# A change to a kernel

A Trainium2 kernel in raw Bass. Each change is traced through the code before it is run; then its result is given, and at the end why.

## The inputs

From the reference program:

~~~python
kernel_name = 'mk_prb_d1_jaxref_r8_89fa24'
~~~

The reference program's inputs, by name, type and shape:

~~~text
L0_attn_hidden_states: float32 [2, 1024, 512]
L0_attn_Wq: float32 [512, 4096]
L0_attn_bq: float32 [4096]
L0_attn_Wk: float32 [512, 1024]
L0_attn_bk: float32 [1024]
L0_attn_Wv: float32 [512, 1024]
L0_attn_bv: float32 [1024]
L0_attn_Wo: float32 [4096, 512]
L0_attn_bo: float32 [512]
L0_ffn_W_base: float32 [512, 512]
L0_ffn_b_base: float32 [512]
L0_ffn_W_gate: float32 [8, 512]
L0_ffn_W_thr: float32 [1, 512]
L0_ffn_b_thr: float32 [1]
L0_ffn_A: float32 [8, 16, 512]
L0_ffn_B: float32 [8, 512, 16]
~~~

## The kernel

This version passes the check below. Parts that the changes do not touch are left out, as marked.

~~~python
import concourse.bass as bass
from concourse import mybir
from contextlib import ExitStack
B, S, HID = 2, 1024, 512
H, GROUPS, D = 32, 8, 128
RH = H // GROUPS
E, R = 8, 16
P = 128
KT = HID // P
ST = S // P
CH = 512
TC = CH // P
SLOTS = TC + ST
# ... lines 14 to 20 stand in the diff
MAX_THR = 1.0 / 8.0
SCALING = 2.0
UNITS = 2 * RH + 2
PRE_UNITS = 4
def chunk_block(s):
# ... lines 26 to 29 left out
def score_tile(s):
    if s < 3:
        return False, TC + 1 + s
    if 7 <= s < 11:
        return True, s - 7
    if s == 11:
        return True, TC
# ... lines 37 to 43 stand in the diff
    if r == 1 and has_next and s in (5, 7):
        found.append(("vproj", 2 + s // 7))
    if r == RH - 1 and has_next and s == 10:
        found.append(("vturn", 2))
    if r >= 2 or has_prev:
        slots = OUT_SLOTS[r]
        if s in slots:
            found.append(("out", 0 if r >= 2 else -1,
                          (len(OUT_SLOTS[r - 1]) if r % 2 else 0) + slots.index(s)))
    return found
def proj_target(j):
    ahead, j = divmod(j, UNITS)
    if j < PRE_UNITS:
        return ("k", "q")[j % 2], j // 2, ahead * RH
    return "q", j % 2, (j - PRE_UNITS) // 2 + 1 + ahead * RH
def build(nc, x, wq, wk, wv, wo, bqkv, bo, wbase, bbase, wgate, bthr, badapt, tables, rinv_row, out):
# ... lines 60 to 64 left out
    with ctx:
        def sb(name, shape, dt=f32):
            return ctx.enter_context(nc.sbuf_tensor(name, shape, dt))
        def sem(name):
            return ctx.enter_context(nc.semaphore(name))
        HI, LO = 0, 1
        xnT = sb("xnT", [P, 2, KT, S], f32r)
        kT = sb("kT", [P, 2, S], f32r)
        qT = sb("qT", [P, 2, S], f32r)
        v = sb("v", [P, 2, ST, D], f32r)
        ctxT = sb("ctxT", [P, 2, RH, S], f32r)
        acc = sb("acc", [P, ST, HID])
        prob = sb("prob", [P, TC * CH + TC * S])
        probT = sb("probT", [P, LAG, 2, CH], f32r)
# ... lines 79 to 81 left out
        wv_parts = sb("wv_parts", [P, 2, KT, D], f32r)
# ... lines 83 to 86 left out
        biased = sb("biased", [P, 2, CH])
        rotated = sb("rotated", [P, 2, CH])
        crossed = sb("crossed", [P, 2, CH])
        vT = sb("vT", [P, S])
        rinv_wide = sb("rinv_wide", [P, 2, CH])
        normed = sb("normed", [P, CH])
        cos_sin = sb("cos_sin", [P, 2, S])
# ... lines 94 to 97 left out
        bias = sb("bias", [P, GROUPS * NB + 3])
        bias_now = sb("bias_now", [P, NB])
        neg_max = sb("neg_max", [P, ST])
        row_sum = sb("row_sum", [P, ST])
        rinv = sb("rinv", [P, ST])
        stats = sb("stats", [P, ST, 6])
        moments = sb("moments", [P, 6, ST])
        rstd = sb("rstd", [P, 4, ST])
# ... lines 106 to 110 left out
        def prob_tile(i):
            if i < TC:
                return prob[:, i * CH:(i + 1) * CH]
            at = TC * CH + (i - TC) * S
            return prob[:, at:at + S]
        ffn = ctxT[:, :, :, :].rearrange("p a r s -> p (a r s)")
        wb_parts = ffn[:, 0:2 * KT * HID].rearrange("p (a k n) -> p a k n", a=2, k=KT)
        at = 2 * KT * HID
        wg_parts = ffn[:, at:at + 2 * KT * NGATE].rearrange("p (a k n) -> p a k n", a=2, k=KT)
        at += 2 * KT * NGATE
        ba_parts = ffn[:, at:at + 2 * HID].rearrange("p (a n) -> p a n", a=2)
        gated_parts = v[:, :, 0, :]
        wb_raw = prob[:, 0:KT * HID].rearrange("p (k n) -> p k n", k=KT)
        at = KT * HID
        wg_raw = prob[:, at:at + KT * NGATE].rearrange("p (k n) -> p k n", k=KT)
        at += KT * NGATE
        ba_raw = prob[:, at:at + HID]
# ... lines 128 to 132 left out
        gated = vT[:, 0:2 * P].rearrange("p (a n) -> p a n", a=2)
        scores = ctx.enter_context(nc.psum_tensor("scores", [P, 4, CH], f32))
        turned = ctx.enter_context(nc.psum_tensor("turned", [P, LAG, CH], f32))
        attended = ctx.enter_context(nc.psum_tensor("attended", [P, CH], f32))
        shared = ctx.enter_context(nc.psum_tensor("shared", [P, CH], f32))
        def score_bank(i):
            if i < TC:
# ... lines 140 to 150 stand in the diff
        var_ready = sem("var_ready")
        rstd_ready = sem("rstd_ready")
        stat_step = sem("stat_step")
        sqrt_done = sem("sqrt_done")
        xn_ready = sem("xn_ready")
# ... lines 156 to 171 left out
        wq_split, wk_split, wv_split, wo_split = (sem("wq_split"), sem("wk_split"),
                                                  sem("wv_split"), sem("wo_split"))
# ... lines 174 to 176 left out
        block_turned = sem("block_turned")
# ... lines 178 to 193 left out
        proj_lo = sem("proj_lo")
        v_done = sem("v_done")
        v_biased = sem("v_biased")
        v_turned = sem("v_turned")
        v_hi = sem("v_hi")
# ... lines 199 to 206 stand in the diff
            return G * (RH * SLOTS) + (r * SLOTS + s)
        def chunk_no(G, r, c):
            return G * (2 * RH) + (2 * r + c)
        def head_no(G, r):
            return G * RH + r
# ... lines 212 to 215 left out
        def out_no(G, p, t):
            return G * (2 * ST) + (p * ST + t)
        def wait_shared_bank(eng, G, unit):
            kind = unit[0]
            if kind == "proj":
                eng.wait_ge(proj_biased, unit_no(G, unit[1]) + 1)
            elif kind == "vproj":
                eng.wait_ge(v_biased, v_no(G, unit[1]) + 1)
            elif kind == "vturn":
# ... lines 225 to 240 stand in the diff
                    sp.wait_ge(wq_split, head_no(G, r) * 2)
                sp.dma_start(wq_raw[:, :, :], wq[bass.ds(g * RH + r, 1), :, :, :]
                             .rearrange("o p k d -> (o p) k d")).then_inc(wq_in, 16)
            def load_k(g, G, ahead):
                if ahead:
                    sp.wait_ge(wk_split, (G + ahead) * 2)
                sp.dma_start(wk_raw[:, :, :], wk[bass.ds(g + ahead, 1), :, :, :]
                             .rearrange("o p k d -> (o p) k d")).then_inc(wk_in, 16)
            def load_v(g, G, ahead):
                if ahead:
                    sp.wait_ge(wv_split, (G + ahead) * 2)
                sp.dma_start(wv_raw[:, :, :], wv[bass.ds(g + ahead, 1), :, :, :]
                             .rearrange("o p k d -> (o p) k d")).then_inc(wv_in, 16)
            def load_o(g, G, p, first=False):
                if not first:
# ... lines 256 to 261 stand in the diff
                sp.dma_start(rinv_row[c, :, :], rinv[:, c * TC:(c + 1) * TC]).then_inc(rinv_out, 16)
# ... lines 263 to 274 stand in the diff
                G0 = b * GROUPS
                load_k(0, G0, 0)
                load_v(0, G0, 0)
                load_q(0, G0, 0, True)
                load_q(0, G0, 1)
# ... lines 280 to 291 left out
                        if r == 0 or r < RH - 1 and has_next:
                            load_q(g, G, r + 3)
                group(0, G0, False, True)
                with sp.Fori(1, GROUPS - 1) as g:
# ... lines 296 to 307 stand in the diff
                zeros = zero[:, 0:1]
                for _ in raw.shape[2:]:
                    zeros = zeros.unsqueeze(2)
                pool.tensor_tensor(hi, raw, zeros.to_broadcast(list(raw.shape)), ALU.add)\
                    .then_inc(done, 1)
                pool.wait_ge(done, count + 1)
                pool.tensor_tensor(lo, raw, hi.bitcast(f32), ALU.subtract).then_inc(done, 1)
            def split_q(G, r):
# ... lines 316 to 319 left out
                split(wq_parts[:, HI, :, :], wq_parts[:, LO, :, :], wq_raw[:, :, :],
                      wq_split, head_no(G, r) * 2)
            def split_k(G, ahead):
# ... lines 323 to 325 left out
                split(wk_parts[:, HI, :, :], wk_parts[:, LO, :, :], wk_raw[:, :, :],
                      wk_split, (G + ahead) * 2)
            def split_v(G, ahead):
# ... lines 329 to 331 left out
                split(wv_parts[:, HI, :, :], wv_parts[:, LO, :, :], wv_raw[:, :, :],
                      wv_split, (G + ahead) * 2)
            def split_o(G, p, has_prev):
                pool.wait_ge(wo_in, (G * 2 + (p + 1)) * 16)
                if has_prev:
                    pool.wait_ge(out_done, out_no(G, p - 1, 0))
                split(wo_parts[:, p, HI, :, :], wo_parts[:, p, LO, :, :], wo_raw[:, :, :],
                      wo_split, (G * 2 + p) * 2)
            def rotate(G, j):
# ... lines 341 to 345 left out
                pool.tensor_tensor(rotated[:, a, :], biased[:, a, :],
                                   cos_sin[:, 0, c * CH:(c + 1) * CH], ALU.mult)\
                    .then_inc(proj_cos, 1)
            def rotated_low(G, j):
                what, c, _ = proj_target(j)
                to = (qT if what == "q" else kT)[:, :, c * CH:(c + 1) * CH]
                pool.wait_ge(proj_hi, unit_no(G, j) + 1)
                pool.tensor_tensor(to[:, LO, :], rotated[:, j % 2, :], to[:, HI, :].bitcast(f32),
                                   ALU.subtract).then_inc(proj_lo, 1)
            def ctx_low(G, r, c):
                to = ctxT[:, :, r % RH, c * CH:(c + 1) * CH]
                pool.wait_ge(ctx_hi, chunk_no(G, r, c) + 1)
                pool.tensor_tensor(to[:, LO, :], normed[:, :], to[:, HI, :].bitcast(f32),
                                   ALU.subtract).then_inc(ctx_lo, 1)
            def group(G, has_prev, has_next):
                for r in range(RH):
                    for s in range(SLOTS):
# ... lines 363 to 366 left out
                        for u in units_of(r, s - PART_LAG, has_prev, has_next):
                            if u[0] == "proj":
                                rotated_low(G, u[1])
                        for u in units_of(r, s, has_prev, has_next):
                            if u[0] == "proj":
# ... lines 372 to 378 left out
                        if s == 10 and r == 2 and has_next:
                            split_k(G, 1)
                        if s == 2 and r == 2:
                            split_o(G, 1, has_prev)
# ... lines 383 to 397 stand in the diff
                split_q(G0, 1)
                group(G0, False, True)
                with pool.Fori(1, GROUPS - 1) as g:
# ... lines 401 to 407 stand in the diff
                return act.activation(to, source, ACT.Copy)
            def exponentials(G, r, i, first):
                n = (i + 1) * P
                c = i // TC
                act.wait_ge(max_ready, tile_no(G, r, i) + 1)
                if not first:
                    act.wait_ge(block_turned, slot_no(G, r - 1, i if c == 0 else TC + i) + 1)
                    if i % TC == 0:
                        act.wait_ge(rinv_ready, chunk_no(G, r - 1, c) + 1)
                act.activation(prob_tile(i)[:, 0:n], score_bank(i)[:, 0:n], ACT.Exp,
                               bias=neg_max[:, i:i + 1], accum_out=row_sum[:, i:i + 1])\
                   .then_inc(exp_done, 1)
            def block_high(G, r, s, first):
                a, at = s % 2, block_start(s)
                act.wait_ge(block_turned, slot_no(G, r, s) + 1)
                if not first or s >= LAG:
                    act.wait_ge(block_used, slot_no(G, r, s - LAG) + 1)
                copy(probT[:, a, HI, at:CH], turned[:, a, at:CH]).then_inc(block_hi, 1)
            def projected(G, j):
                what, _, r = proj_target(j)
                if j < PRE_UNITS:
                    column = bias[:, GROUPS * NB + (what == "k"):GROUPS * NB + 1 + (what == "k")]
                else:
                    column = bias_now[:, r - 1:r] if what == "q" else bias_now[:, RH:RH + 1]
                    act.wait_ge(bias_moved, G + 1)
                act.wait_ge(proj_done, unit_no(G, j) + 1)
# ... lines 434 to 440 stand in the diff
                to = (qT if what == "q" else kT)[:, HI, c * CH:(c + 1) * CH]
                act.wait_ge(proj_rotated, unit_no(G, j) + 1)
                if j >= PRE_UNITS:
                    i = TC - 1 if what == "q" and c == 0 else ST - 1
                    act.wait_ge(scored, tile_no(G, r - 1, i) + 1)
                copy(to, rotated[:, j % 2, :]).then_inc(proj_hi, 1)
            def v_projected(G, k):
                c = k % 2
                act.wait_ge(v_done, v_no(G, k) + 1)
# ... lines 450 to 456 stand in the diff
            def v_high(G, k, has_prev):
                u = k % 2
                act.wait_ge(v_turned, v_no(G, k) + 1)
# ... lines 460 to 466 stand in the diff
                    act.wait_ge(out_done, out_no(G, r // 2 - 1, 0))
                copy(ctxT[:, HI, r % RH, c * CH:(c + 1) * CH], normed[:, :]).then_inc(ctx_hi, 1)
            def group(G, g, has_prev, has_next):
                for r in range(RH):
                    first = not r and not has_prev
                    for s in range(SLOTS):
# ... lines 473 to 484 left out
                        for u in units_of(r, s, has_prev, has_next):
                            if u[0] == "proj":
                                projected(G, u[1])
                            if u[0] == "vproj":
                                v_projected(G, u[1])
                            if u[0] == "vturn":
                                v_high(G, u[1], has_prev)
                        for u in units_of(r, s - PART_LAG, has_prev, has_next):
                            if u[0] == "proj":
# ... lines 494 to 506 stand in the diff
                        act.wait_ge(x_turned, T + 1)
# ... lines 508 to 513 stand in the diff
                            act.wait_ge(moe_done, T - 2)
                        copy(gated_parts[:, HI, :], shared[:, 0:P]).then_inc(gated_hi, 1)
                    if 1 <= k <= ST:
                        bank = scores[:, 2 + (k - 1) % 2, :]
                        act.wait_ge(gate_max, T)
                        act.activation(gate[:, 0, :], bank[:, E * R:E * R + E], ACT.Exp,
                                       bias=thr[:, 0:1], accum_out=thr[:, 1:2])\
                           .then_inc(gate_exp, 1)
# ... lines 522 to 527 stand in the diff
                projected(G0, 2)
                rotated_high(G0, 1)
                projected(G0, 3)
                rotated_high(G0, 2)
                v_projected(G0, 0)
# ... lines 533 to 535 left out
                move_bias(0)
                for i in range(TC + 1):
                    exponentials(G0, 0, i, True)
                group(G0, 0, False, True)
                with act.Fori(1, GROUPS - 1) as g:
# ... lines 541 to 547 stand in the diff
                dve.wait_ge(scored, tile_no(G, r, i) + 1)
                dve.reduce_max(neg_max[:, i:i + 1], score_bank(i)[:, 0:(i + 1) * P], AX.X,
                               negate=True).then_inc(max_ready, 1)
            def inverse(G, r, c, first):
                dve.wait_ge(exp_done, tile_no(G, r, TC * c + TC - 1) + 1)
# ... lines 553 to 556 left out
            def block_low(G, r, s):
                a, at = s % 2, block_start(s)
                dve.wait_ge(block_hi, slot_no(G, r, s) + 1)
                dve.tensor_tensor(probT[:, a, LO, at:CH], turned[:, a, at:CH],
                                  probT[:, a, HI, at:CH].bitcast(f32), ALU.subtract)\
                   .then_inc(block_lo, 1)
            def cross(G, j):
# ... lines 564 to 569 left out
                for to, of in ((0, half), (half, 0)):
                    dve.tensor_tensor(crossed[to:to + half, a, :], biased[of:of + half, a, :],
                                      cos_sin[of:of + half, 1, c * CH:(c + 1) * CH], ALU.mult)\
# ... lines 573 to 575 left out
                dve.wait_ge(proj_cos, n + 1)
                dve.wait_ge(proj_sin, n * 2 + 2)
                dve.tensor_tensor(rotated[:, a, :], rotated[:, a, :], crossed[:, a, :], ALU.add)\
                   .then_inc(proj_rotated, 1)
            def v_low(G, k):
# ... lines 581 to 587 stand in the diff
                dve.wait_ge(block_used, slot_no(G, r, TC - 1 if c == 0 else SLOTS - 1) + 1)
                dve.wait_ge(rinv_in, (n + 1) * 16)
                if not first:
                    dve.wait_ge(ctx_lo, n)
                dve.tensor_tensor(normed[:, :].rearrange("p (t q) -> p t q", t=TC),
                                  attended[:, :].rearrange("p (t q) -> p t q", t=TC),
# ... lines 594 to 596 left out
            def add_out(G, p, t):
                dve.wait_ge(out_done, out_no(G, p, t) + 1)
                dve.wait_ge(out_added, out_no(G, p - 1, t) + 1)
                dve.tensor_tensor(acc[:, t, :], acc[:, t, :], shared[:, :], ALU.add)\
                   .then_inc(out_added, 1)
            def add_out_first(G, t):
                dve.wait_ge(out_done, out_no(G, 0, t) + 1)
                dve.tensor_tensor(acc[:, t, :], acc[:, t, :], shared[:, :], ALU.add)\
                   .then_inc(out_added, 1)
            def group(G, has_prev, has_next):
                for r in range(RH):
                    first = not r and not has_prev
                    for s in range(SLOTS):
# ... lines 610 to 616 left out
                        for u in units_of(r, s - 2, has_prev, has_next):
                            if u[0] == "proj":
# ... lines 619 to 623 left out
                        for u in units_of(r, s - 1, has_prev, has_next):
                            if u[0] == "proj":
                                cross(G, u[1])
                        for u in units_of(r, s, has_prev, has_next):
                            if u[0] == "vturn":
                                v_low(G, u[1])
                            if u[0] == "out":
                                if has_prev:
# ... lines 632 to 638 stand in the diff
               .then_inc(const_ok, 1)
            with dve.Fori(0, B) as b:
# ... lines 641 to 649 stand in the diff
                    even, odd = stats[:, four, 0:3], stats[:, four, 3:6]
                    dve.tensor_tensor(moments[:, 0, four], even[:, :, 1], odd[:, :, 1], ALU.add)
                    dve.tensor_tensor(moments[:, 1, four], even[:, :, 1], odd[:, :, 1],
                                      ALU.subtract)
                    chained(dve.tensor_tensor(moments[:, 2, four], even[:, :, 2], odd[:, :, 2],
                                              ALU.add), stat_step, b * 14 + (7 * h + 2))
                    dve.tensor_scalar(moments[:, 3, four], moments[:, 0, four], 0.5, None,
                                      ALU.mult)
                    dve.tensor_tensor(moments[:, 4, four], moments[:, 1, four],
                                      moments[:, 1, four], ALU.mult)
                    chained(dve.tensor_scalar(moments[:, 5, four], moments[:, 2, four],
                                              1.0 / HID, EPS, ALU.mult, ALU.add),
                            stat_step, b * 14 + (7 * h + 3))
                    chained(dve.scalar_tensor_tensor(rstd[:, 0, four], moments[:, 4, four], 0.25,
                                                     moments[:, 5, four], ALU.mult, ALU.add),
                            var_ready, b * 2 + (h + 1))
                    dve.wait_ge(sqrt_done, b * 2 + (h + 1))
                    chained(dve.reciprocal(rstd[:, 2, four], rstd[:, 1, four]),
                            stat_step, b * 14 + (7 * h + 4))
                    chained(dve.tensor_tensor(rstd[:, 3, four], rstd[:, 2, four],
                                              rstd[:, 2, four], ALU.mult),
                            stat_step, b * 14 + (7 * h + 5))
                    chained(dve.tensor_tensor(rstd[:, 3, four], rstd[:, 3, four],
                                              rstd[:, 0, four], ALU.mult),
                            stat_step, b * 14 + (7 * h + 6))
                    chained(dve.tensor_scalar(rstd[:, 3, four], rstd[:, 3, four], -0.5, 1.5,
                                              ALU.mult, ALU.add),
                            stat_step, b * 14 + (7 * h + 7))
                    chained(dve.tensor_tensor(rstd[:, 2, four], rstd[:, 2, four],
                                              rstd[:, 3, four], ALU.mult),
                            rstd_ready, b * 2 + (h + 1))
                def normalised(t):
                    T = b * ST + t
                    if t >= 2:
                        dve.wait_ge(x_turned, T - 1)
                    dve.tensor_scalar(xn[:, t % 2, :], acc[:, t, :], moments[:, 3, t:t + 1],
                                      rstd[:, 2, t:t + 1], ALU.subtract, ALU.mult)\
                       .then_inc(xn_ready, 1)
                def gating(t):
                    T = b * ST + t
                    bank = scores[:, 2 + t % 2, :]
# ... lines 691 to 693 left out
                    dve.reduce_max(thr[:, 0:1], bank[:, E * R:E * R + E], AX.X, negate=True)\
# ... lines 695 to 700 left out
                    step(dve.tensor_scalar(gate[:, 1, :], gate[:, 0, :], thr[:, 3:4], thr[:, 6:7],
                                           ALU.mult, ALU.subtract), 4)
# ... lines 703 to 707 left out
                    chained(dve.tensor_scalar(gate[:, 3, :], gate[:, 2, :], thr[:, 9:10], SCALING,
                                              ALU.mult, ALU.mult), weight_step, T * 2 + 2)
                    if t >= 2:
                        dve.wait_ge(gated_turned, T - 1)
                    dve.tensor_tensor(gated[:, t % 2, :].rearrange("p (e r) -> p e r", e=E),
# ... lines 713 to 719 stand in the diff
                    if k + 1 < ST:
                        normalised(k + 1)
                    if k < ST:
                        dve.wait_ge(x_hi, T + 1)
                        part = xnT[:, :, :, k * P:(k + 1) * P]
                        dve.tensor_tensor(part[:, LO, :, :],
# ... lines 726 to 731 stand in the diff
                                          gated_parts[:, HI, :].bitcast(f32), ALU.subtract)\
                           .then_inc(gated_lo, 1)
                    if 1 <= k <= ST:
# ... lines 735 to 740 stand in the diff
                        dve.wait_ge(moe_done, T - 1)
                        dve.wait_ge(bias_added, T - 1)
# ... lines 743 to 748 stand in the diff
                v_low(G0, 0)
                for i in range(TC + 1):
                    row_max(G0, 0, i)
                dve.wait_ge(ffn_added, b * ST + ST)
                group(G0, False, True)
                with dve.Fori(1, GROUPS - 1) as g:
                    group(b * GROUPS + g, True, True)
                last = G0 + (GROUPS - 1)
                group(last, True, False)
# ... lines 758 to 764 stand in the diff
                for n, (a, c) in enumerate(((HI, HI), (HI, LO), (LO, HI))):
                    mm = pe.matmul(to, lhs[a], rhs[c], start=first and n == 0,
                                   stop=last and n == 2)
                return mm
            def parts(t, *at):
                return t[(slice(None), HI, *at)], t[(slice(None), LO, *at)]
            def score(G, r, i, first):
# ... lines 772 to 780 left out
                bank = score_bank(i)
                q = parts(qT, slice(i * P, (i + 1) * P))
                n = (i + 1) * P
                for at in range(0, n, CH):
                    to = min(at + CH, n)
                    diagonal = to == n
                    mm = product(bank[:, at:to], q, parts(kT, slice(at, to)), last=not diagonal)
                    if diagonal:
                        mm = pe.matmul(bank[:, n - P:n], ident_b[:, :], mask_b[:, :],
                                       start=False, stop=True)
                mm.then_inc(scored, 1)
            def turn_block(G, r, s, first):
# ... lines 793 to 797 left out
                for i in range(block_start(s) // P, TC):
                    mm = pe.matmul(turned[:, s % 2, i * P:(i + 1) * P],
                                   prob_tile(TC * c + i)[:, j * P:(j + 1) * P], ident[:, :],
                                   is_transpose=True)
                mm.then_inc(block_turned, 1)
            def attend(G, r, s, first):
# ... lines 804 to 808 left out
                pe.wait_ge(block_lo, slot_no(G, r, s) + 1)
                at = block_start(s)
                product(attended[:, at:CH], parts(v, j),
                        (probT[:, s % 2, HI, at:CH], probT[:, s % 2, LO, at:CH]),
# ... lines 813 to 818 stand in the diff
                else:
# ... lines 820 to 842 stand in the diff
            def project_out(G, p, t):
                pe.wait_ge(ctx_lo, chunk_no(G, 2 * p + 1, t // TC) + 1)
                pe.wait_ge(wo_split, G * 4 + (2 * p + 2))
                for h in range(2):
                    r = (2 * p + h) % RH
                    mm = product(shared[:, :], parts(ctxT, r, slice(t * P, (t + 1) * P)),
                                 (wo_parts[:, p % 2, HI, h, :], wo_parts[:, p % 2, LO, h, :]),
                                 first=h == 0, last=h == 1)
                mm.then_inc(out_done, 1)
            def unit(G, u):
                if u[0] == "proj":
                    project(G, u[1])
                elif u[0] == "vproj":
                    project_v(G, u[1])
                elif u[0] == "vturn":
# ... lines 858 to 860 left out
            def group(G, has_prev, has_next):
                previous = ("out", -2, ST - 1) if has_prev else ("vturn", 0)
                for r in range(RH):
                    first = not r and not has_prev
                    for s in range(SLOTS):
# ... lines 866 to 870 left out
                        elif not first:
                            attend(G, r - 1, s - LAG + SLOTS, False)
# ... lines 873 to 882 left out
            with pe.Fori(0, B) as b:
                for k in range(ST + 2):
                    T = b * ST + k
                    if k < ST:
# ... lines 887 to 889 left out
                        for i in range(KT):
                            mm = pe.matmul(turned[:, k % 2, i * P:(i + 1) * P],
                                           xn[:, k % 2, i * P:(i + 1) * P], ident[:, :],
                                           is_transpose=True)
                        mm.then_inc(x_turned, 1)
                    if k >= 2:
                        pe.wait_ge(gated_ready, T - 1)
                        if k > 2:
                            pe.wait_ge(gated_lo, T - 2)
                        pe.matmul(shared[:, 0:P], gated[:, k % 2, :], ident[:, :],
                                  is_transpose=True).then_inc(gated_turned, 1)
# ... lines 901 to 907 stand in the diff
                            pe.wait_ge(gated_ready, T - 2)
                        for i in range(KT):
                            mm = product(scores[:, 2 + t % 2, 0:NGATE], parts(xnT, i, tile),
# ... lines 911 to 922 stand in the diff
                                (gated_parts[:, HI, :], gated_parts[:, LO, :]),
                                (ba_parts[:, HI, :], ba_parts[:, LO, :]),
# ... lines 925 to 938 stand in the diff
                    score(G0, 0, i, True)
                group(G0, False, True)
                with pe.Fori(1, GROUPS - 1) as g:
                    group(b * GROUPS + g, True, True)
                last = G0 + (GROUPS - 1)
                previous = group(last, True, False)
                for s in (SLOTS - 2, SLOTS - 1):
                    attend(last, RH - 1, s, False)
                for t in range(ST):
# ... lines 948 to 954 stand in the diff
    inv_freq = (1.0 / np.power(np.float32(10000.0),
                               np.arange(half, dtype=np.float32) / np.float32(half))).astype(np.float32)
    angle = (np.arange(S, dtype=np.float32)[None, :] * inv_freq[:, None]).astype(np.float32)
    scale = float(D) ** -0.25
    cos = np.cos(angle.astype(np.float64)) * scale
    sin = np.sin(angle.astype(np.float64)) * scale
    tables = np.zeros((P, 2 * S + 2 * P), np.float32)
    tables[:half, 0:S] = tables[half:, 0:S] = cos
    tables[:half, S:2 * S] = sin
    tables[half:, S:2 * S] = -sin
    tables[:, 2 * S:2 * S + P] = np.eye(P)
    tables[:, 2 * S + P:] = np.where(np.tril(np.ones((P, P), bool)), 0.0, -1e30)
    return tables
def kernel(**inputs):
# ... lines 969 to 978 left out
    for g in range(GROUPS):
        n = (g + 1) % GROUPS
        bias_rows += [bq[g * RH + 1], bq[g * RH + 2], bq[g * RH + 3], bq[n * RH], bk[n], bv[n]]
    bias_rows += [bq[0], bk[0], bv[0]]
    arrays = {
        "in_x": a["L0_attn_hidden_states"],
        "in_wq": by_rows(a["L0_attn_Wq"], H),
        "in_wk": by_rows(a["L0_attn_Wk"], GROUPS),
        "in_wv": by_rows(a["L0_attn_Wv"], GROUPS),
        "in_wo": a["L0_attn_Wo"].reshape(H, D, HID),
# ... lines 989 to 1000 left out
    args = [nc.dram_tensor(n, v.shape, f32, kind="ExternalInput").ap() for n, v in arrays.items()]
    args.append(nc.dram_tensor("rinv_row", (2, P, TC), f32, kind="Internal").ap())
    args.append(nc.dram_tensor("out", (B, S, HID), f32, kind="ExternalOutput").ap())
    build(nc, *args)
    return run_bass_kernel_spmd(nc, [arrays], core_ids=[0]).results[0]["out"]
~~~

## The check

Each version is built for the chip and then run in the instruction-level simulator with its race detector on. The run must end, and the outputs must be finite and agree with the reference within bounds. A version can fail by a data race, a semaphore race, a deadlock, NaN or inf, wrong values, a read of memory that it has not written, or a refusal by the build. The simulator fills memory that was never written with NaN and refuses most reads of bytes that still belong to an earlier tile.

## Change 1, to the kernel above

~~~diff
--- before.py
+++ after.py
@@ -14,7 +14,7 @@
 LAG = 2
 PART_LAG = 2
 PROJ_SLOTS = ((1, 3), (1, 3), (1, 3), (0, 1, 3, 5))
-OUT_SLOTS = ((0, 6, 8, 9, 10, 11), (9, 11), (0, 6, 8, 9, 10, 11), (8, 11))
+OUT_SLOTS = ((0, 4, 8, 9, 10, 11), (9, 11), (0, 4, 6, 8, 9, 11), (7, 11))
 NGATE = E * R + E + 2
 NB = RH + 2
 EPS = 1e-5
@@ -37,7 +37,7 @@
     return None
 def units_of(r, s, has_prev, has_next):
     found = []
-    if r == 0 and s == 4:
+    if r == 0 and s == 6:
         found.append(("vturn", 1))
     if (r < RH - 1 or has_next) and s in PROJ_SLOTS[r]:
         found.append(("proj", PRE_UNITS + 2 * r + PROJ_SLOTS[r].index(s)))
@@ -140,11 +140,18 @@
                 return scores[:, i, :]
             b = 2 * (i % 2)
             return scores[:, b:b + 2, :].rearrange("p b n -> p (b n)")
+        def unit_bank(kind, n):
+            if (kind, n) in (("proj", 1), ("proj", 3), ("vproj", 1)):
+                return attended[:, :]
+            return shared[:, :]
         const_in = sem("const_in")
+        table_in = sem("table_in")
+        loads_over = sem("loads_over")
         const_ok = sem("const_ok")
         zero_ok = sem("zero_ok")
         x_in = [sem(f"x_in{i}") for i in range(2)]
-        ffn_in = sem("ffn_in")
+        wb_in, wg_in, ffn_in = sem("wb_in"), sem("wg_in"), sem("ffn_in")
+        ffn_hi = sem("ffn_hi")
         ffn_split = sem("ffn_split")
         bias_ok = sem("bias_ok")
         bias_added = sem("bias_added")
@@ -199,8 +206,7 @@
         v_lo = sem("v_lo")
         out_done = sem("out_done")
         out_added = sem("out_added")
-        stored = sem("stored")
-        batch_over = sem("batch_over")
+        stored = [sem(f"stored{i}") for i in range(2)]
         def tile_no(G, r, i):
             return G * (RH * ST) + (r * ST + i)
         def slot_no(G, r, s):
@@ -225,16 +231,11 @@
                 eng.wait_ge(v_lo, v_no(G, unit[1]) + 1)
             else:
                 eng.wait_ge(out_added, out_no(G, unit[1], unit[2]) + 1)
-        def wait_batch_stored(eng, b):
-            eng.wait_ge(batch_over, b + 1)
         block = ctx.enter_context(nc.Block())
         @block.sync
         def _(sp):
-            sp.dma_start(cos_sin[:, :, :], tables[:, 0:2 * S].rearrange("p (a s) -> p a s", a=2))\
-              .then_inc(const_in, 16)
             sp.dma_start(ident[:, :], tables[:, 2 * S:2 * S + P]).then_inc(const_in, 16)
             sp.dma_start(mask[:, :], tables[:, 2 * S + P:2 * S + 2 * P]).then_inc(const_in, 16)
-            sp.dma_start(bias[:, :], bqkv).then_inc(const_in, 16)
             sp.dma_start(bthr_wide[:, :], bthr.partition_broadcast(P)).then_inc(const_in, 16)
             def load_q(g, G, r, first=False):
                 if not first:
@@ -256,6 +257,9 @@
                     sp.wait_ge(wo_split, (G * 2 + p) * 2)
                 sp.dma_start(wo_raw[:, :, :], wo[bass.ds(g * RH + 2 * p, 2), :, :]
                              .rearrange("h d n -> d h n")).then_inc(wo_in, 16)
+            def load_x(b, t):
+                sp.dma_start(acc[:, t, :], x[bass.ds(b, 1), t * P:(t + 1) * P, :]
+                             .rearrange("o p n -> (o p) n")).then_inc(x_in[t // TC], 16)
             def spread_rinv(G, r, c):
                 n = chunk_no(G, r, c)
                 sp.wait_ge(rinv_ready, n + 1)
@@ -263,12 +267,15 @@
                 sp.wait_ge(rinv_out, G * (2 * RH * 16) + (2 * r + c + 1) * 16)
                 sp.dma_start(rinv_wide[:, c, :], rinv_row[c, :, :].rearrange("p t -> (p t)")
                              .partition_broadcast(P)).then_inc(rinv_in, 16)
+            sp.sem_inc(stored[1], 1)
             with sp.Fori(0, B) as b:
-                for t in range(ST):
-                    sp.dma_start(acc[:, t, :], x[bass.ds(b, 1), t * P:(t + 1) * P, :]
-                                 .rearrange("o p n -> (o p) n")).then_inc(x_in[t // 4], 16)
-                sp.dma_start(wb_raw, wbase).then_inc(ffn_in, 16)
-                sp.dma_start(wg_raw, wgate).then_inc(ffn_in, 16)
+                for t in range(TC):
+                    load_x(b, t)
+                sp.dma_start(wg_raw, wgate).then_inc(wg_in, 16)
+                sp.dma_start(wb_raw, wbase).then_inc(wb_in, 16)
+                sp.wait_ge(stored[1], b * (TC * 16) + 1)
+                for t in range(TC, ST):
+                    load_x(b, t)
                 sp.dma_start(ba_raw, badapt).then_inc(ffn_in, 16)
                 sp.dma_start(bias_sum, bbase.partition_broadcast(P)).then_inc(ffn_in, 16)
                 sp.dma_start(bias_o, bo.partition_broadcast(P)).then_inc(ffn_in, 16)
@@ -296,12 +303,9 @@
                     group(g, b * GROUPS + g, True, True)
                 last = GROUPS - 1
                 group(last, G0 + last, True, False)
-                for t in range(ST):
-                    sp.wait_ge(out_added, b * (2 * GROUPS * ST) + ((2 * GROUPS - 1) * ST + t + 1))
-                    sp.dma_start(out[bass.ds(b, 1), t * P:(t + 1) * P, :]
-                                 .rearrange("o p n -> (o p) n"), acc[:, t, :]).then_inc(stored, 16)
-                sp.wait_ge(stored, b * (16 * ST) + 16 * ST)
-                sp.sem_inc(batch_over, 1)
+                sp.wait_ge(stored[0], b * (TC * 16) + TC * 16)
+                sp.sem_inc(loads_over, 1)
+            sp.wait_ge(stored[1], B * TC * 16 + 1)
         @block.gpsimd
         def _(pool):
             def split(hi, lo, raw, done, count):
@@ -383,15 +387,19 @@
             pool.memset(zero[:, :], 0.0).then_inc(zero_ok, 1)
             pool.wait_ge(zero_ok, 1)
             with pool.Fori(0, B) as b:
-                pool.wait_ge(ffn_in, b * (16 * 5) + 16 * 5)
-                split(wb_parts[:, HI, :, :], wb_parts[:, LO, :, :], wb_raw, ffn_split, b * 6)
-                split(wg_parts[:, HI, :, :], wg_parts[:, LO, :, :], wg_raw, ffn_split, b * 6 + 2)
-                split(ba_parts[:, HI, :], ba_parts[:, LO, :], ba_raw, ffn_split, b * 6 + 4)
+                for n, (hi, lo, raw) in enumerate((
+                        (wg_parts[:, HI, :, :], wg_parts[:, LO, :, :], wg_raw),
+                        (wb_parts[:, HI, :, :], wb_parts[:, LO, :, :], wb_raw),
+                        (ba_parts[:, HI, :], ba_parts[:, LO, :], ba_raw))):
+                    pool.wait_ge(ffn_hi, b * 3 + (n + 1))
+                    pool.tensor_tensor(lo, raw, hi.bitcast(f32), ALU.subtract)\
+                        .then_inc(ffn_split, 1)
                 pool.tensor_tensor(bias_sum, bias_sum, bias_o, ALU.add).then_inc(bias_ok, 1)
                 G0 = b * GROUPS
                 split_k(G0, 0)
                 split_q(G0, 0)
                 split_v(G0, 0)
+                pool.wait_ge(table_in, 16 * 2)
                 for j in range(PRE_UNITS):
                     rotate(G0, j)
                     rotated_low(G0, j)
@@ -401,7 +409,7 @@
                     group(b * GROUPS + g, True, True)
                 group(G0 + (GROUPS - 1), True, False)
                 ctx_low(G0 + (GROUPS - 1), RH - 1, 1)
-                wait_batch_stored(pool, b)
+                pool.wait_ge(out_done, b * (2 * GROUPS * ST) + 2 * GROUPS * ST)
         @block.scalar
         def _(act):
             def copy(to, source):
@@ -434,7 +442,7 @@
                 if j >= 2:
                     act.wait_ge(proj_cos, unit_no(G, j - 1))
                     act.wait_ge(proj_sin, unit_no(G, j - 1) * 2)
-                act.activation(biased[:, j % 2, :], shared[:, :], ACT.Identity,
+                act.activation(biased[:, j % 2, :], unit_bank("proj", j), ACT.Identity,
                                bias=column).then_inc(proj_biased, 1)
             def rotated_high(G, j):
                 what, c, r = proj_target(j)
@@ -450,7 +458,7 @@
                 if k >= 2:
                     act.wait_ge(v_turned, v_no(G, k - 2) + 1)
                 column = bias_now[:, RH + 1:RH + 2] if k >= 2 else bias[:, GROUPS * NB + 2:]
-                act.activation(vT[:, c * CH:(c + 1) * CH], shared[:, :], ACT.Identity,
+                act.activation(vT[:, c * CH:(c + 1) * CH], unit_bank("vproj", k), ACT.Identity,
                                bias=column).then_inc(v_biased, 1)
             def move_bias(g):
                 copy(bias_now[:, :], bias[:, bass.ds(g * NB, NB)]).then_inc(bias_moved, 1)
@@ -460,7 +468,7 @@
                 if k > 1 or has_prev:
                     act.wait_ge(block_used, slot_no(G, (k // 2) * RH - 1, TC + TC * u + TC - 1) + 1)
                 copy(v[:, HI, TC * u:TC * (u + 1), :].rearrange("p t d -> p (t d)"),
-                     shared[:, :]).then_inc(v_hi, 1)
+                     unit_bank("vturn", k)).then_inc(v_hi, 1)
             def ctx_high(G, r, c, has_prev):
                 act.wait_ge(ctx_normed, chunk_no(G, r, c) + 1)
                 if c == 0 and r % 2 == 0 and has_prev:
@@ -494,13 +502,20 @@
                                 rotated_high(G, u[1])
                         if r == RH - 1 and s == SLOTS - 2 and has_next:
                             move_bias(g + 1)
+            def square_root(b, h):
+                act.wait_ge(var_ready, b * 2 + (h + 1))
+                act.activation(rstd[:, 1, TC * h:TC * h + TC], rstd[:, 0, TC * h:TC * h + TC],
+                               ACT.Sqrt).then_inc(sqrt_done, 1)
+            act.wait_ge(x_in[1], TC * 16)
+            act.dma_start(cos_sin[:, :, :], tables[:, 0:2 * S].rearrange("p (a s) -> p a s", a=2))\
+               .then_inc(table_in, 16)
+            act.dma_start(bias[:, :], bqkv).then_inc(table_in, 16)
             with act.Fori(0, B) as b:
-                if True:
-                    for h in range(2):
-                        act.wait_ge(var_ready, b * 2 + (h + 1))
-                        act.activation(rstd[:, 1, 4 * h:4 * h + 4], rstd[:, 0, 4 * h:4 * h + 4],
-                                       ACT.Sqrt).then_inc(sqrt_done, 1)
-                act.wait_ge(const_in, 16 * 5)
+                act.wait_ge(wg_in, b * 16 + 16)
+                copy(wg_parts[:, HI, :, :], wg_raw).then_inc(ffn_hi, 1)
+                square_root(b, 0)
+                act.wait_ge(wb_in, b * 16 + 16)
+                copy(wb_parts[:, HI, :, :], wb_raw).then_inc(ffn_hi, 1)
                 for k in range(ST + 2):
                     T = b * ST + k
                     if k < ST:
@@ -508,6 +523,10 @@
                         copy(xnT[:, HI, :, k * P:(k + 1) * P],
                              turned[:, k % 2, :].rearrange("p (k s) -> p k s", k=KT))\
                             .then_inc(x_hi, 1)
+                    if k == 1:
+                        square_root(b, 1)
+                        act.wait_ge(ffn_in, b * (16 * 3) + 16 * 3)
+                        copy(ba_parts[:, HI, :], ba_raw).then_inc(ffn_hi, 1)
                     if k >= 2:
                         act.wait_ge(gated_turned, T - 1)
                         if k > 2:
@@ -522,6 +541,7 @@
                         act.activation(thr[:, 2:3], bank[:, E * R + E:E * R + E + 1], ACT.Exp,
                                        bias=neg_bthr[:, 0:1], scale=-1.0).then_inc(gate_exp, 1)
                 G0 = b * GROUPS
+                act.wait_ge(table_in, 16 * 2)
                 projected(G0, 0)
                 projected(G0, 1)
                 rotated_high(G0, 0)
@@ -541,7 +561,11 @@
                     group(b * GROUPS + g, g, True, True)
                 group(G0 + (GROUPS - 1), GROUPS - 1, True, False)
                 ctx_high(G0 + (GROUPS - 1), RH - 1, 1, True)
-                wait_batch_stored(act, b)
+                for t in range(ST):
+                    act.wait_ge(out_added, out_no(G0 + (GROUPS - 1), 1, t) + 1)
+                    act.dma_start(out[bass.ds(b, 1), t * P:(t + 1) * P, :]
+                                  .rearrange("o p n -> (o p) n"), acc[:, t, :])\
+                       .then_inc(stored[t // TC], 16)
         @block.vector
         def _(dve):
             def row_max(G, r, i):
@@ -581,7 +605,7 @@
                 u = k % 2
                 dve.wait_ge(v_hi, v_no(G, k) + 1)
                 to = v[:, :, TC * u:TC * (u + 1), :].rearrange("p a t d -> p a (t d)")
-                dve.tensor_tensor(to[:, LO, :], shared[:, :], to[:, HI, :].bitcast(f32),
+                dve.tensor_tensor(to[:, LO, :], unit_bank("vturn", k), to[:, HI, :].bitcast(f32),
                                   ALU.subtract).then_inc(v_lo, 1)
             def normalise(G, r, c, first=False):
                 n = chunk_no(G, r, c)
@@ -632,7 +656,7 @@
                                     add_out(G, u[1], u[2])
                                 else:
                                     add_out_first(G, u[2])
-            dve.wait_ge(const_in, 16 * 5)
+            dve.wait_ge(const_in, 16 * 3)
             dve.tensor_copy(ident_b[:, :], ident[:, :]).then_inc(const_ok, 1)
             dve.tensor_copy(mask_b[:, :], mask[:, :]).then_inc(const_ok, 1)
             dve.tensor_scalar(neg_bthr[:, 0:1], bthr_wide[:, :], -1.0, None, ALU.mult)\
@@ -641,9 +665,9 @@
                 def chained(instruction, done, count):
                     instruction.then_inc(done, 1)
                     dve.wait_ge(done, count)
-                for h in range(2):
-                    four = slice(4 * h, 4 * h + 4)
-                    dve.wait_ge(x_in[h], b * 64 + 64)
+                def statistics(h):
+                    four = slice(TC * h, TC * h + TC)
+                    dve.wait_ge(x_in[h], b * (TC * 16) + TC * 16)
                     for t in range(4 * h, 4 * h + 4):
                         last = dve.bn_stats(stats[:, t, :], acc[:, t, :])
                     chained(last, stat_step, b * 14 + (7 * h + 1))
@@ -713,7 +737,7 @@
                                       bank[:, 0:E * R].rearrange("p (e r) -> p e r", e=E),
                                       gate[:, 3, :].unsqueeze(2).to_broadcast([P, E, R]),
                                       ALU.mult).then_inc(gated_ready, 1)
-                dve.wait_ge(bias_ok, b + 1)
+                statistics(0)
                 normalised(0)
                 for k in range(ST + 2):
                     T = b * ST + k
@@ -726,6 +750,8 @@
                                           turned[:, k % 2, :].rearrange("p (k s) -> p k s", k=KT),
                                           part[:, HI, :, :].bitcast(f32), ALU.subtract)\
                            .then_inc(x_lo, 1)
+                    if k == 1:
+                        statistics(1)
                     if k >= 2:
                         dve.wait_ge(gated_hi, T - 1)
                         dve.tensor_tensor(gated_parts[:, LO, :], shared[:, 0:P],
@@ -735,6 +761,8 @@
                         gating(k - 1)
                     if k >= 2:
                         t = k - 2
+                        if t == 0:
+                            dve.wait_ge(bias_ok, b + 1)
                         dve.wait_ge(xn_ready, T - 1)
                         dve.tensor_tensor(acc[:, t, :], acc[:, t, :], bias_sum, ALU.add)\
                            .then_inc(bias_added, 1)
@@ -743,6 +771,7 @@
                         dve.tensor_tensor(acc[:, t, :], acc[:, t, :], scores[:, t % 2, :], ALU.add)\
                            .then_inc(ffn_added, 1)
                 G0 = b * GROUPS
+                dve.wait_ge(table_in, 16 * 2)
                 for j in range(PRE_UNITS):
                     cross(G0, j)
                     rotate(G0, j)
@@ -758,7 +787,6 @@
                 normalise(last, RH - 1, 1)
                 for t in range(ST):
                     add_out(last, 1, t)
-                wait_batch_stored(dve, b)
         @block.tensor
         def _(pe):
             def product(to, lhs, rhs, first=True, last=True):
@@ -813,6 +841,7 @@
                         first=j == 0, last=j == TC * c + TC - 1).then_inc(block_used, 1)
             def project(G, j):
                 what, c, r = proj_target(j)
+                bank = unit_bank("proj", j)
                 if what == "q":
                     pe.wait_ge(wq_split, head_no(G, r) * 2 + 2)
                     w = wq_parts
@@ -820,23 +849,25 @@
                     pe.wait_ge(wk_split, (G + r // RH) * 2 + 2)
                     w = wk_parts
                 for k in range(KT):
-                    mm = product(shared[:, :], parts(w, k),
+                    mm = product(bank, parts(w, k),
                                  parts(xnT, k, slice(c * CH, (c + 1) * CH)),
                                  first=k == 0, last=k == KT - 1)
                 mm.then_inc(proj_done, 1)
             def project_v(G, k):
                 c = k % 2
+                bank = unit_bank("vproj", k)
                 pe.wait_ge(wv_split, (G + k // 2) * 2 + 2)
                 for b in range(KT):
-                    mm = product(shared[:, :], parts(wv_parts, b),
+                    mm = product(bank, parts(wv_parts, b),
                                  parts(xnT, b, slice(c * CH, (c + 1) * CH)),
                                  first=b == 0, last=b == KT - 1)
                 mm.then_inc(v_done, 1)
             def turn_v(G, k):
                 u = k % 2
+                bank = unit_bank("vturn", k)
                 pe.wait_ge(v_biased, v_no(G, k) + 1)
                 for i in range(TC):
-                    mm = pe.matmul(shared[:, i * P:(i + 1) * P],
+                    mm = pe.matmul(bank[:, i * P:(i + 1) * P],
                                    vT[:, (TC * u + i) * P:(TC * u + i + 1) * P], ident[:, :],
                                    is_transpose=True)
                 mm.then_inc(v_turned, 1)
@@ -901,7 +932,7 @@
                     if 1 <= k <= ST:
                         t = k - 1
                         if t == 0:
-                            pe.wait_ge(ffn_split, b * 6 + 6)
+                            pe.wait_ge(ffn_split, b * 3 + 1)
                         pe.wait_ge(x_lo, T)
                         tile = slice(t * P, (t + 1) * P)
                         if t >= 2:
@@ -911,12 +942,16 @@
                                          (wg_parts[:, HI, i, :], wg_parts[:, LO, i, :]),
                                          first=i == 0, last=i == KT - 1)
                         mm.then_inc(gate_done, 1)
+                        if t == 0:
+                            pe.wait_ge(ffn_split, b * 3 + 2)
                         if t >= 2:
                             pe.wait_ge(ffn_added, T - 2)
                         for i in range(KT):
                             product(scores[:, t % 2, :], parts(xnT, i, tile),
                                     (wb_parts[:, HI, i, :], wb_parts[:, LO, i, :]),
                                     first=i == 0, last=False)
+                    if k == 2:
+                        pe.wait_ge(ffn_split, b * 3 + 3)
                     if k >= 2:
                         pe.wait_ge(gated_lo, T - 1)
                         product(scores[:, k % 2, :],
@@ -925,14 +960,13 @@
                                 first=False).then_inc(moe_done, 1)
                 G0 = b * GROUPS
                 for j in range(PRE_UNITS):
-                    if j:
-                        wait_shared_bank(pe, G0, ("proj", j - 1))
+                    if j >= 2:
+                        wait_shared_bank(pe, G0, ("proj", j - 2))
                     project(G0, j)
+                wait_shared_bank(pe, G0, ("proj", PRE_UNITS - 2))
+                project_v(G0, 0)
                 wait_shared_bank(pe, G0, ("proj", PRE_UNITS - 1))
-                project_v(G0, 0)
-                wait_shared_bank(pe, G0, ("vproj", 0))
                 project_v(G0, 1)
-                wait_shared_bank(pe, G0, ("vproj", 1))
                 turn_v(G0, 0)
                 pe.wait_ge(ffn_added, b * ST + ST)
                 for i in range(TC + 1):
@@ -948,7 +982,6 @@
                     wait_shared_bank(pe, last, previous)
                     previous = ("out", 1, t)
                     project_out(last, 1, t)
-                wait_batch_stored(pe, b)
 def position_tables():
     import numpy as np
     half = D // 2
~~~

### Trace

1. The hunks, in order.
- OUT_SLOTS for heads 0, 2 and 3 move; "vturn" 1 moves from slot 4 to 6.
- `unit_bank` sends proj 1, proj 3 and vproj 1 to `attended`. New semaphores: `table_in`, `loads_over`, `wb_in`, `wg_in`, `ffn_hi`, and `stored` as a pair. `batch_over` goes.
- SP: tables and bias leave its queue; x loads are split in halves; wg and wb get own semaphores; output stores leave SP.
- Pool: computes only the low parts; waits `table_in`; ends on `out_done`.
- ACT: reads `unit_bank`, copies the high parts, takes square roots at two places, loads the tables, issues stores.
- DVE: `const_in` is 48; `statistics(0)` and `(1)` are separated; `bias_ok` is waited later; `table_in` is added.
- PE: banks, `ffn_split` counts 1, 2, 3 per batch, prefix waits.

2. Unit indices. Head 0 has 6 out slots and head 1 has 2, giving t = 0..5 and 6, 7. Heads 2 and 3 give 6 + 2 as well. All eight tiles of each p occur once. Within a head, r=0 has proj 1, 3, out 0, 4, 8..11 and vturn 6; r=2 has proj 1, 3 and out 0, 4, 6, 8, 9, 11; r=3 has proj 0, 1, 3, 5, out 7, 11 and vturn 10. No slot holds two units.

3. Does an out unit now precede its data? At r=2, t=4 moves from slot 10 to 9 and waits `ctx_lo` of head 1, chunk 1. That chunk's last block, slot 11, is attended at r=2, s=1. The slots of `normalise` and `ctx_low` are left out; eight slots remain, so the printed lines show no cycle. At s=4, t=1 belongs to chunk 0, attended by s=5 of the head before.

4. Is v's second half late with vturn 1 at slot 6? Chunk 1 has slots 4..11 with j = 0..7, so j=4 is slot 8, attended at s=10. The turn, `v_high` and `v_low` are all issued at s=6. `v_high` waits `block_used` for slot 11 of the previous head, attended at s=1. The wait inside `attend` is left out, so its exact slot stays unseen; the data need itself is met four slots ahead.

5. PSUM in the prefix. Project 0 writes `shared`, 1 `attended`; 2 waits `proj_biased` for 0, 3 waits it for 1. `project_v(0)` waits for proj 2 (`shared`), `project_v(1)` for proj 3 (`attended`). `turn_v(G0, 0)` writes `shared`, last read by the vproj 0 activation; `pe.wait_ge(v_biased, v_no(G, k) + 1)` covers it. Group units have proj j >= 4 and vproj 2, 3, so all use `shared`, and readers use the same function. Every wait is on the previous user of that bank.

6. May the first attend overwrite `attended` before ACT reads vproj 1? PE waits `block_lo`, DVE waits `block_hi`, and ACT issues that copy after its prefix (lines 533 to 535 left out; `v_projected(G0, 1)` must lie among them or earlier for vT to be filled before the group). The Trainium skill's PSUM page calls the ScalarE queue strict FIFO, and a copy's completion chains through `block_hi`. That closes the bank. In batch 1, project 1 writes `attended` after the last `normalise`, because `project_out` waited `ctx_lo`.

7. FFN weights. ACT waits `wg_in` 16, copies wg, then waits `wb_in` 16 and copies wb; at k=1 it waits `ffn_in` 48 (ba, bias_sum, bias_o) and copies ba. Pool's loop order is wg, wb, ba with `ffn_hi` 1, 2, 3. `ffn_split` becomes 1, 2, 3; PE waits 1 before the gate product, 2 before the base product, 3 at k=2. In batch 1 the values are 4, 5, 6 on both sides. Pool's bias addition follows `ffn_hi` 3, which followed `ffn_in` 48, so both its inputs have landed. DVE waits `bias_ok` before its first use of `bias_sum`.

8. Statistics. `statistics(0)` waits `x_in[0]` 64; ACT answers `var_ready` 1 between its wg and wb copies. At k=1 DVE runs `normalised(2)` (half 0), x_lo of tile 1, then `statistics(1)`. ACT at k=1 finishes x_hi of tile 1, then waits `var_ready` 2. DVE's x_lo needs only that x_hi, so no cycle. `normalised(4)` comes at k=3. `stat_step` runs 1..7, then 8..14, as before. ACT reaches its k=1 gate exponential after the square root, while DVE reaches `gating(0)` after `statistics(1)`: matching order.

9. Constants. Three DMAs remain on `const_in`, total 48, which DVE awaits in full. `cos_sin` and `bias` bring `table_in` to 32; ACT, Pool and DVE each wait 32 before `projected`, `rotate` and `cross`. ACT's wait `x_in[1]` 64 before its loop needs only SP, whose wait on `stored[1]` at b=0 is for 1, supplied by `sp.sem_inc(stored[1], 1)`. No cycle.

10. Without `batch_over`, can batch 1 overwrite live bytes? Loads of acc 0..3 follow `stored[0]` 64, that is, four complete stores. Loads of 4..7 follow `stored[1]` 65 = 1 + 64, met only with all four stores. The raw weights land in `prob` after `stored[0]`: its stores follow `out_added`, hence `out_done`, and PE issued all `turn_block` work earlier; the skill's TensorE page has matmuls complete in program order.

11. The sharpest case is `wb_parts`, a view of ctxT, while PE may still project tiles 4..7. SP can load wg and wb after only tiles 0..3. But ACT has executed `act.wait_ge(out_added, out_no(G0 + (GROUPS - 1), 1, t) + 1)` for t up to 7 before its next copy, so PE has read all of ctxT. Pool waits `out_done` 128 too. DVE writes acc only after `x_in`. The count for t=0, b=0 is 7·16+8+1 = 121, equal to the old 15·8+1.

12. Is mixing the +1 with DMA increments a semaphore race? The wait for 1 follows the `sem_inc` on SP, and the first store comes only after the x loads behind that wait. Later waits 65 and 129 are each a complete sum. The skill's DMA page, however, says a DMA semaphore must be 0 at its first DMA use, and this one is 1. Every printed wait is still a full sum, so no early pass follows; whether a builder check enforces that rule is not shown. `loads_over` has no printed waiter and is harmless.

13. End of run: SP waits `stored[0]` 128 in the loop and `stored[1]` 129 after it, so all output has landed. ACT's stores are plain copies, legal on its queue.

14. Weighing: no fault is established. The riskiest new access is ACT's copy into ctxT at the start of batch 1, closed by its `out_added` waits. Remaining doubt lies in the +1 on a DMA semaphore and in the unseen slots of `attend` and `ctx_low`. The forecast is a pass.

Verdict before the run: it passes the check (chance of passing: 79 in 100).

### Result

The version passed the check.

## Why change 1 passed

A near version deadlocked:

~~~text
DeadlockException: Deadlock detected!
simulate(): machine quiescent with 48 timeline(s) still parked — deadlock:
  core 0 I-1214: parked on SemWait { wait: SyncWait { sync_type: semaphore, id: 113, ant_name: Some("var_ready"), wait_mode: sem_ge_reg, wait_value: None, wait_reg: Some("Activation_tmp_1211") }, receive_overhead_ns: 8 }
  core 0 I-123: parked on SemWait { wait: SyncWait { sync_type: semaphore, id: 137, ant_name: Some("wq_split"), wait_mode: sem_ge_reg, wait_value: None, wait_reg: Some("SP_tmp_120") }, receive_overhead_ns: 0 }
[cut]
~~~

From that version to this one:

~~~diff
--- before.py
+++ after.py
@@ -147,4 +147,5 @@
         const_in = sem("const_in")
         table_in = sem("table_in")
+        loads_over = sem("loads_over")
         const_ok = sem("const_ok")
         zero_ok = sem("zero_ok")
@@ -303,10 +304,6 @@
                 last = GROUPS - 1
                 group(last, G0 + last, True, False)
-                sp.wait_ge(wk_split, b * (2 * GROUPS) + 2 * GROUPS)
-                sp.wait_ge(wv_split, b * (2 * GROUPS) + 2 * GROUPS)
-                sp.wait_ge(wq_split, b * (2 * H) + 2 * H)
-                sp.wait_ge(wo_split, b * (4 * GROUPS) + 4 * GROUPS)
-                sp.wait_ge(block_turned, b * (H * SLOTS) + H * SLOTS)
                 sp.wait_ge(stored[0], b * (TC * 16) + TC * 16)
+                sp.sem_inc(loads_over, 1)
             sp.wait_ge(stored[1], B * TC * 16 + 1)
         @block.gpsimd
@@ -522,8 +519,4 @@
                 for k in range(ST + 2):
                     T = b * ST + k
-                    if k == 1:
-                        square_root(b, 1)
-                        act.wait_ge(ffn_in, b * (16 * 3) + 16 * 3)
-                        copy(ba_parts[:, HI, :], ba_raw).then_inc(ffn_hi, 1)
                     if k < ST:
                         act.wait_ge(x_turned, T + 1)
@@ -531,4 +524,8 @@
                              turned[:, k % 2, :].rearrange("p (k s) -> p k s", k=KT))\
                             .then_inc(x_hi, 1)
+                    if k == 1:
+                        square_root(b, 1)
+                        act.wait_ge(ffn_in, b * (16 * 3) + 16 * 3)
+                        copy(ba_parts[:, HI, :], ba_raw).then_inc(ffn_hi, 1)
                     if k >= 2:
                         act.wait_ge(gated_turned, T - 1)
~~~

The easiest place to break was the new `if k == 1:` block on ACT. `square_root(b, 1)` waits for `var_ready` 2 in batch 0. DVE produces that in `statistics(1)`, which stands behind its k=1 `dve.wait_ge(x_hi, T + 1)`, also for 2. In this version ACT issues the x_hi copy of k=1 first, then the square root, so DVE can go on.

The near version had the block ahead of the copy. ACT then waited for `var_ready`, DVE for `x_hi` 2, and the increment of `x_hi` stood behind ACT's wait: a cycle of two. The printed part of the message shows ACT's side of it: I-1214 is parked on `var_ready` through `Activation_tmp_1211`. DVE's side is not among the printed lines and follows from the code. The values sit in registers, so batch 0 is likely rather than printed.

SP's I-123 on `wq_split` is a consequence. ACT's third `ffn_hi` increment also lay behind the square root. Pool waits for it before `split_q`, and `load_q(0, G0, 1)` waits for `wq_split` 2, likely this instruction.

The rule comes from the code: a wait placed ahead of the increment that its own producer needs can never be met. The SP waits dropped in the same diff are not in this cycle.

The trace in hindsight. Step 8 decided it: it set ACT's x_hi before the `var_ready` wait and found no cycle, the very order the near version broke. One phrase there is too narrow: "DVE's x_lo needs only that x_hi". `normalised(2)` comes first on DVE and waits for `x_turned` 1; PE meets that at k=0, so the conclusion stands. Recounted and right: 48 and 32 on the loads, 65 and 129 on `stored[1]`, 121 and 128 at the batch end. Steps 3, 4 and 6 leaned on left-out lines; the pass settles them for the simulator. It also shows that neither the build nor the simulator refused the +1 on `stored[1]`. The Trainium skill's DMA page wants such a semaphore at 0 at first DMA use; the chip is not run. Step 14 ranked the ctxT copy as riskiest, though the k=1 order was the tighter place.

To carry over. When a block that waits on another engine is moved into a pipelined loop, check that every increment of the waiting engine which that other engine needs before its answer is issued ahead of the wait, in the same trip or an earlier one.
